# A change to a kernel

A Trainium2 kernel in raw Bass. Each change is traced through the code before it is run; then its result is given, and at the end why.

## The inputs

From the reference program:

~~~python
kernel_name = 'mk_adaln_ffn_d2_seqx_r4_9d24b6'
~~~

The reference program's inputs, by name, type and shape:

~~~text
x: float32 [128, 64, 1024]
itok_B_0_15: int32 [128]
itok_B_6_15: int32 [128]
L0_cond_weights: float32 [16, 64, 64]
L0_ffn_Wq: float32 [64, 1024]
L0_ffn_Wr: float32 [48, 64]
L0_ffn_aux_keys: float32 [256, 64]
L0_ffn_aux_values: float32 [256, 1024]
L0_ffn_Wvd: float32 [64, 1024]
L0_ffn_Wvu: float32 [1024, 64]
L0_ffn_Wu1: float32 [256, 1024]
L0_ffn_bu1: float32 [256]
L0_ffn_Wu2: float32 [1, 256]
L0_ffn_bu2: float32 [1]
L0_ffn_gate_w1: float32 []
L0_ffn_gate_bias: float32 []
L0_ffn_log_rel: float32 [256]
L1_cond_base_weight: float32 [1024, 1024]
L1_cond_base_bias: float32 [1024]
L1_cond_lora_A_w: float32 [32, 16, 1024]
L1_cond_lora_B_w: float32 [32, 1024, 16]
L1_ffn_W_base: float32 [1024, 1024]
L1_ffn_b_base: float32 [1024]
L1_ffn_enc0: float32 [32, 1024]
L1_ffn_enc1: float32 [8, 1024]
L1_ffn_coefs0: float32 [3, 1024, 32]
L1_ffn_coefs1: float32 [3, 1024, 8]
L1_ffn_mask0: bool [3, 1024, 32]
L1_ffn_mask1: bool [3, 1024, 8]
~~~

## The kernel

This version passes the check below. Parts that the changes do not touch are left out, as marked.

~~~python
from contextlib import ExitStack
import numpy as np
import concourse.bass as bass
from concourse import mybir
F32 = mybir.dt.float32
F32R = mybir.dt.float32r
F16 = mybir.dt.float16
BF16 = mybir.dt.bfloat16
I32 = mybir.dt.int32
U8 = mybir.dt.uint8
ALU = mybir.AluOpType
ACT = mybir.ActivationFunctionType
# ... lines 13 to 15 left out
NT = BATCH * CH // P
KC = HID // P
HALF = HID // 2
# ... lines 19 to 57 left out
def build(nc, t):
    with ExitStack() as top:
        def sem(name):
            return top.enter_context(nc.semaphore(name))
        def tile(stack, name, shape, dt=F32, side="left"):
            return stack.enter_context(nc.sbuf_tensor(name, shape, dt, side=side))
# ... lines 64 to 67 left out
        pair = [top.enter_context(nc.psum_tensor(f"pair{n}", [P, HID], F32)) for n in range(4)]
# ... lines 69 to 85 left out
        with ExitStack() as folding:
# ... lines 87 to 96 left out
            v["psum"] = pair[0:2]
# ... lines 98 to 102 left out
            setup = setup_stage(nc, t, g, v, f_, pair, sem, tile, folding)
# ... lines 104 to 122 left out
            fold = fold_stage(nc, t, g, v, f_, pair, sem, tile)
        early.close()
        f_["m16_lo"] = tile(top, "m16_lo", [P, 7, KC // 2, HALF], F16, side="right")
        with ExitStack() as running:
            main = main_stage(nc, t, g, v, f_, pair, sem, tile, running)
# ... lines 128 to 153 left out
def var_load(sp, t, g, v, n, slot):
    x_off = sp.snap(n * (P * HID)) if not isinstance(n, int) else n * P * HID
    used = sp.snap(n - (VSLOTS - 1)) if not isinstance(n, int) else n - (VSLOTS - 1)
    ids = [sp.value_load(g["cond_ids"][:, bass.ds(n * 2 + b, 1)], min_val=0, max_val=NCOND - 1)
           for b in range(2)]
    offs = [sp.snap(i * (CH * 4 * CH)) for i in ids]
# ... lines 160 to 169 left out
def var_hi(act, g, v, n, slot, s, turn):
# ... lines 171 to 176 left out
    act.copy(v["v_hi"][:, s, :], v["v_x"][:, slot, :]).then_inc(v["v_hi_ready"], 1)
def var_lo(pool, v, n, slot, s):
    ready = n + 1 if isinstance(n, int) else pool.snap(n + 1)
    pool.wait_ge(v["v_hi_ready"], ready)
# ... lines 181 to 191 left out
        last = product3(pe, out[:, c], w_hi, w_lo, v["v_hi"][:, s, c], v["v_lo"][:, s, c], True, True)
# ... lines 193 to 205 left out
LEFT, RIGHT = slice(0, HALF), slice(HALF, HID)
def setup_stage(nc, t, g, v, f_, pair, sem, tile, folding):
# ... lines 208 to 234 left out
    cs_ps, k_ps, z0 = pair[2], pair[3], pair[2]
    def cs_parts(cs):
        return ((cs[0:RENC, LEFT], cs_ps[0:RENC, LEFT]),
# ... lines 238 to 291 left out
    def scalar(act):
        def rows_high(n):
            var_hi(act, g, v, n, slot_of(n), n % 2, turn(n))
        def block_high(b):
            act.wait_ge(f_["raw_loaded"], 16 * b + 16)
            act.copy(f_["blk_hi"][:, b], f_["blk_raw"][:]).then_inc(f_["bhi_ready"], 1)
        def k_high(k):
            act.wait_ge(f_["k_sum_ready"], 2 * k + 2)
            act.copy(k_hi[:, k, :], kf[:, k, :]).then_inc(f_["k_hi_ready"], 1)
# ... lines 301 to 305 left out
        act.copy(w_kinds[:, :, 0, :], w_raw[:]).then_inc(s["w_hi_ready"], 1)
        act.wait_ge(s["w_plus_ready"], 1)
        act.copy(w_kinds[:, :, 2, :], w_plus[:]).then_inc(s["w_hi_ready"], 1)
        act.wait_ge(s["enc_in"], 16)
        act.copy(enc_hi[:], enc[:]).then_inc(s["enc_hi_ready"], 1)
# ... lines 311 to 337 left out
        act.copy(f_["bk_hi_sb"][:], z0[:]).then_inc(f_["evac_hi_ready"], 1)
    def gpsimd(pool):
        def k_low(k):
            pool.wait_ge(f_["k_hi_ready"], k + 1)
            pool.tensor_tensor(k_lo[:, k, RIGHT], kf[:, k, RIGHT], f(k_hi[:, k, RIGHT]), ALU.subtract
# ... lines 343 to 360 left out
    def tensor(pe):
        def cs_part(k):
            pe.wait_ge(s["wsum_ready"], 1)
            pe.wait_ge(fourier_in[k // 2], 16)
            for c in (LEFT, slice(HALF, HALF + 1)):
# ... lines 366 to 368 left out
        def k_chunk(k):
            e = slice(k * P, (k + 1) * P)
            for h, c in enumerate((LEFT, RIGHT)):
# ... lines 372 to 377 left out
        def first_block(k):
# ... lines 379 to 382 left out
            for c in (LEFT, RIGHT):
# ... lines 384 to 409 left out
    def vector(dve):
# ... lines 411 to 435 left out
        def k_sum(k):
            dve.wait_ge(wbase_in[k // 2], 16)
            for h, c in enumerate((LEFT, RIGHT)):
                dve.wait_ge(f_["k_mm_done"], 2 * k + h + 1)
                dve.tensor_tensor(kf[:, k, c], kf[:, k, c], k_ps[:, c], ALU.add).then_inc(f_["k_sum_ready"], 1)
        def k_low(k):
            dve.wait_ge(f_["k_hi_ready"], k + 1)
            dve.tensor_tensor(k_lo[:, k, LEFT], kf[:, k, LEFT], f(k_hi[:, k, LEFT]), ALU.subtract
# ... lines 444 to 480 left out
    return {"sp": sync, "act": scalar, "pool": gpsimd, "pe": tensor, "dve": vector}
def left_block(t, off):
    return bass.AP(t["left_blocks"].tensor, off, [[HID, P], [P, KC], [1, P]])
def fold_stage(nc, t, g, v, f_, pair, sem, tile):
# ... lines 485 to 488 left out
    zpair = pair[2:4]
# ... lines 490 to 504 left out
    def scalar(act):
        def block_hi(b, i):
            act.wait_ge(s["raw_loaded"], b * 16 + 16)
            act.copy(blk_hi[:, i], blk_raw[:]).then_inc(s["bhi_ready"], 1)
        def load_block(b):
            fixed = isinstance(b, int)
            act.wait_ge(s["blo_ready"], b if fixed else act.snap(b))
            act.dma_start(blk_raw[:], left_block(t, b * P * HID if fixed else act.snap(b * (P * HID)))
# ... lines 513 to 522 left out
        def one(b, i, evac, last=False, old_rows=False):
            row_hi(b, 1, i)
            if old_rows:
                store(b - 1)
# ... lines 527 to 541 left out
        def evac_m(b):
            def go(z):
                act.copy(m32[:, bass.ds(b - LBLK, 1), LEFT].rearrange("p a n -> p (a n)"), z[:, LEFT]
                         ).then_inc(s["evac_hi_ready"], 1)
            return go
        def evac_bk(b):
            def go(z):
                act.wait_ge(s["bk_stored"], b * 32)
                act.copy(bk_hi, z[:]).then_inc(s["evac_hi_ready"], 1)
            return go
        def store(b):
            act.wait_ge(s["banks_free"], b + 3)
            for part, src in (("bk_hi", bk_hi), ("bk_lo", bk_lo)):
                act.dma_start(t[part][b * P:(b + 1) * P, :], f(src)).then_inc(s["bk_stored"], 16)
# ... lines 556 to 577 left out
        for b in range(1, LBLK):
            one(b, b % 2, evac_bk(b), old_rows=True)
            if b == 1:
                act.wait_ge(g["wvu_in"], 16)
                act.copy(g["wvu_hi"][:], g["wvu_raw"][:]).then_inc(g["wvu_hi_ready"], 1)
        store(LBLK - 1)
# ... lines 584 to 595 left out
        def one(b, i, last=False):
# ... lines 597 to 635 left out
    def vector(dve):
        spacer = g["spacer"][:]
        def one(b, i, evac, beside=None):
            for q in range(PER):
# ... lines 640 to 644 left out
                if beside is not None:
# ... lines 646 to 658 left out
        def evac_m(b, bottom=False):
            def half(k, cols):
                return m32[:, bass.ds(k, 1), cols].rearrange("p a n -> p (a n)")
            def go(z):
                dve.tensor_reduce(g["m_max"][:, bass.ds(b - LBLK, 1)], z[:], AX.X, ALU.max,
                                  apply_absolute_value=True)
                if not bottom:
                    return dve.tensor_tensor(half(b - LBLK, RIGHT), z[:, RIGHT], half(b - LBLK, LEFT), ALU.subtract)
                dve.wait_ge(s["banks_free"], b - KC // 2 + 3)
                return dve.tensor_tensor(half(b - LBLK, RIGHT), z[:, RIGHT], half(b - LBLK - KC // 2, RIGHT),
# ... lines 669 to 686 left out
    return {"sp": sync, "act": scalar, "pool": gpsimd, "pe": tensor, "dve": vector}
def main_stage(nc, t, g, v, f_, pair, sem, tile, st):
    m32, m16_hi, m16_lo = f_["m32"], f_["m16_hi"], f_["m16_lo"]
    b = {}
    for name, shape, dt in (
# ... lines 692 to 696 left out
        ("out_sb", [P, 2, HID], F32),
# ... lines 698 to 722 left out
    def wu_raw():
        return b["out_sb"][:].rearrange("p a (g c) -> p (a g) c", c=KC * GRP)
# ... lines 725 to 743 left out
        return b["unscale"][:, weights, bass.ds(i, 1)]
    def x_stage(eng, i, stage):
        count = i * 2 + stage
        return count if isinstance(i, int) else eng.snap(count)
    HQ = (slice(2 * RANK, PAW), slice(0, HQW))
    LORA = (slice(0, 2 * RANK), slice(HQW, PAW))
    A_GROUP = (0, 2 + NUG + NQG)
    out_ps = pair[0]
    pm_ps = pair[1]
    pa_ps = pair[2][:, 0:HALF]
    mix_ps = pair[2][:, HALF:HID]
    score_ps = pair[3][:, 0:HALF]
    misc_ps = pair[3][:, HALF:HID]
    av_t = b["out_sb"][:].rearrange("p a (k n) -> p (a k) n", n=NSLOT)
    wvd_t = b["p1"][:].rearrange("p (k v) -> p k v", v=BOT)
    wvu_sum = b["p1"][:].rearrange("p (k n) -> p k n", n=P)
    keys, wr, wtw = b["u2"][:, 0:NSLOT], b["th"][0:RDIM, 0:2 * BOT], b["penalty"][0:BOT, 0:2 * BOT]
    router = (b["gelu"], b["penalty"])
    logrel = b["z2"][0:1, :]
    logrel_hi, logrel_lo = b["pa_hi"][0:1, 0, 0:NSLOT], b["pa_lo"][0:1, 0, 0:NSLOT]
    wa_split = a_even[:, 1, :].rearrange("p (l s r) -> p l s r", s=2, r=RANK)
    BLOCKS = B11, T1, B21, T2, T3, T4, B22 = range(7)
    SUMMED = (T3, T4, B22)
    HALVES = KC // 4
    UNITS = [(blk, j) for blk in (B11, T2, B21, T3, T1, T4, B22) for j in range(HALVES)]
    def m_block(blk, j):
        top, bottom = slice(2 * j, 2 * j + 2), slice(KC // 2 + 2 * j, KC // 2 + 2 * j + 2)
        if blk in (B11, T3):
            return m32[:, top, LEFT]
        if blk == T1:
            return m32[:, top, RIGHT]
        return m32[:, bottom, RIGHT] if blk in (T2, B22) else m32[:, bottom, LEFT]
    def m_out(part, blk, j):
        return part[:, blk, 2 * j:2 * j + 2, :]
    def m_units(blk, k):
        return UNITS.index((blk, k // 2)) + 1
    def a_part(i, part):
        whole = a_even[:, part, :] if i % 2 == 0 else a_odd[:, part, :]
        return whole.rearrange("p (k n) -> p k n", k=2)
    loaded = {n: [sem(f"{n}_loaded{p}") for p in range(2)] for n in ("xt", "bd", "wa", "lora")}
    moved = [sem(f"out_slot_moved{p}") for p in range(2)]
    names = ("router_in av_in a_hi_ready a_split wa_mm_done wa_ready wa_stored "
             "wtw_ready router_mm_done router_split logrel_placed vd_mm_done vd_ready "
             "sq_ready sq_mm_done powers_ready m16_hi_ready m16_lo_ready x16_lo_ready "
             "wq_in row_in const_cleared const_done const_hi_ready const_placed lvu_ready ln_ready lsum1_ready "
             "mean_done norm_ready wu_hi_ready wu_split cleared "
             "v_mm_ready wvu_summed va_ready vb_ready gates_ready m_chain t_ready "
             "prod_done sums_done p1_ready c_hi_ready c_lo_ready s_sums s_hi_ready s_lo_ready "
             "xhi_ready s1a_done mixq_done qt_done score_done et_done u_done ut_done "
             "h_done out_done pa_hi_ready pa_lo_ready "
             "q_split z_ready z2_ready arg_ready tanh_ready gelu_ready lsum_ready "
             "ltanh_ready unc_ready clipped unorm_ready gtanh_ready gated "
             "qt_ready top_chain logits_ready negmax_ready exp_ready rsum_ready "
             "scale_ready et_ready u_split ut_ready hhi_ready h_ready out_ready").split()
    s = {n: sem("m_" + n) for n in names}
    XPT = 16 * 3
    BPT = 16 * 2
    WPT = 16 * 2
    LPT = 16 * 6
    def sync(sp):
        def load_x(i, p):
            off = sp.snap(i * (P * HID)) if not isinstance(i, int) else i * P * HID
            used = sp.snap(i - 1) if not isinstance(i, int) else (i - 1 if i > 1 else 0)
            lora = [sp.value_load(g["lora_ids"][:, bass.ds(i * 2 + n, 1)], min_val=0,
                                  max_val=NLORA - 1) for n in range(2)]
            a_off = [sp.snap(c * (P * KC * RANK)) for c in lora]
            if known_positive(used):
                sp.wait_ge(s["s_lo_ready"], used)
            sp.dma_start(b["xt"][:, p, :], bass.AP(t["x_t"].tensor, off, [[HID, P], [1, HID]])
                         ).then_inc(loaded["xt"][p], 16)
            for n in range(2):
                sp.dma_start(b["a_raw"][:, p, n, :],
                             bass.AP(t["lora_a"].tensor, a_off[n], [[KC * RANK, P], [1, KC * RANK]])
                             ).then_inc(loaded["xt"][p], 16)
        def load_conditions(i, q):
            used = sp.snap(i - 3) if not isinstance(i, int) else i - 3
            cond = [sp.value_load(g["cond_ids"][:, bass.ds(i * 2 + n, 1)], min_val=0,
                                  max_val=NCOND - 1) for n in range(2)]
            w_off = [sp.snap(c * (CH * 4 * CH)) for c in cond]
            if known_positive(used):
                sp.wait_ge(s["out_done"], used)
            for n in range(2):
                rows = slice(n * CH, (n + 1) * CH)
                sp.dma_start(f(b["bd"][rows, q, :, rows]),
                             bass.AP(t["w_kinds"].tensor, w_off[n], [[4 * CH, CH], [CH, 4], [1, CH]])
                             ).then_inc(loaded["bd"][q % 2], 16)
        def load_wa(i, p):
            used = sp.snap(i - 1) if not isinstance(i, int) else i - 1
            lora = [sp.value_load(g["lora_ids"][:, bass.ds(i * 2 + n, 1)], min_val=0,
                                  max_val=NLORA - 1) for n in range(2)]
            wa_off = [sp.snap(c * (P * 2 * RANK)) for c in lora]
            if known_positive(used):
                sp.wait_ge(s["h_done"], used)
            for n in range(2):
                sp.dma_start(f(b["wa"][:, p, :, n, :]),
                             bass.AP(t["wa_split"].tensor, wa_off[n], [[2 * RANK, P], [RANK, 2], [1, RANK]])
                             ).then_inc(loaded["wa"][p], 16)
        def load_adapters(i, p):
            used = sp.snap(i - 1) if not isinstance(i, int) else i - 1
            lora = [sp.value_load(g["lora_ids"][:, bass.ds(i * 2 + n, 1)], min_val=0,
                                  max_val=NLORA - 1) for n in range(2)]
            bk_off = [sp.snap(c * (RANK * HID)) for c in lora]
            if known_positive(used):
                sp.wait_ge(s["out_done"], used)
            for n in range(2):
                bk_h = bass.AP(t["bk_hi"].tensor, bk_off[n], [[HID, RANK], [1, HID]])
                bk_l = bass.AP(t["bk_lo"].tensor, bk_off[n], [[HID, RANK], [1, HID]])
                for base, dst, src in ((BOT, "rhs_b", bk_h), (BOT + 2 * RANK, "rhs_b", bk_h),
# ... lines 852 to 860 stand in the diff
        sp.wait_ge(v["v_mm_done"], NT)
        sp.wait_ge(f_["c_chain"], 2 * KC + 1)
        sp.wait_ge(g["base_in"], 64)
        load_x(0, 0)
        sp.dma_start(wr, t["wr"]).then_inc(s["router_in"], 16)
        sp.dma_start(keys, t["keys_t"]).then_inc(s["router_in"], 16)
        sp.dma_start(logrel, t["log_rel"]).then_inc(s["router_in"], 16)
        for p in range(2):
            sp.dma_start(b["out_sb"][:, p, :], t["wu1_t"][:, p, :]).then_inc(moved[p], 16)
        sp.dma_start(b["probs"][:], t["wq_t"][:, 0:NSLOT]).then_inc(s["wq_in"], 16)
        sp.dma_start(b["logits"][:], t["wq_t"][:, NSLOT:]).then_inc(s["wq_in"], 16)
        sp.dma_start(b["gates"][:, 0:3], t["gate_params"]).then_inc(s["row_in"], 16)
        load_x(1, 1)
        sp.wait_ge(s["router_split"], 1)
        for row, src in ((BOT, logrel_hi), (BOT + 1, logrel_lo)):
            for h in range(2):
                sp.dma_start(f(b["router_b"][row:row + 1, h * NSLOT:(h + 1) * NSLOT]), f(src)
                             ).then_inc(s["logrel_placed"], 16)
        sp.wait_ge(s["cleared"], 1)
        load_conditions(0, 0)
        sp.dma_start(b["bu1"][:], t["bu1"]).then_inc(s["row_in"], 16)
        sp.dma_start(b["wu2"][:], t["wu2"]).then_inc(s["row_in"], 16)
        sp.wait_ge(s["const_placed"], 1)
        sp.dma_start(f(b["rhs_c"][2 * RANK:BOT + 1:BOT - 2 * RANK, 1, :]),
                     f(b["rhs_c"][2 * RANK:BOT + 1:BOT - 2 * RANK, 0, :])).then_inc(s["const_placed"], 16)
        sp.wait_ge(s["wu_split"], 1)
        sp.wait_ge(s["v_mm_ready"], 2)
        sp.dma_start(wvd_t, t["wvd_t"]).then_inc(s["av_in"], 16)
        sp.dma_start(av_t, t["av_t"]).then_inc(s["av_in"], 16)
        load_conditions(1, 1)
        sp.wait_ge(s["wa_ready"], 1)
        sp.dma_start(t["wa_split"].rearrange("l p s r -> p l s r"), f(wa_split)
                     ).then_inc(s["wa_stored"], 16)
        sp.wait_ge(s["wa_stored"], 16)
        load_wa(0, 0)
        load_wa(1, 1)
        load_x(2, 0)
        load_x(3, 1)
        for q in (2, 3):
            sp.wait_ge(s["mixq_done"], q - 1)
            load_conditions(q, q)
            load_wa(q, q % 2)
        load_x(4, 0)
        load_x(5, 1)
        sp.wait_ge(s["vb_ready"], 1)
        sp.wait_ge(s["const_cleared"], 1)
        sp.wait_ge(f_["bk_stored"], 32 * LBLK)
        load_adapters(0, 0)
        load_adapters(1, 1)
        def step(n, q):
            p = q % 2
            if p and (not isinstance(n, int) or n + 2 < NT):
                load_x(n + 1, 0)
            if not isinstance(n, int) or n < NT:
                load_conditions(n, q)
                load_wa(n, p)
            if p and (not isinstance(n, int) or n + 2 < NT):
# ... lines 918 to 924 stand in the diff
        for n in range(NT - 4, NT + 4):
            step(n, n % 4)
        for p in range(2):
            sp.wait_ge(moved[p], 16 * (NT // 2 + 1))
    def steps(eng, step):
        for n in range(4):
            step(n, n)
        with eng.Fori(0, NT // 4 - 2) as j:
            for q in range(4):
                step(j * 4 + (4 + q), q)
        for n in range(NT - 4, NT + 3):
            step(n, n % 4)
    def has_new(n):
        return not isinstance(n, int) or n < NT
    def has_mid(n):
# ... lines 940 to 945 stand in the diff
        return q % 2 == 0 and has_mid(n)
    def last_quarter(n, q):
        return q % 2 == 1 and has_old(n) and (not isinstance(n, int) or n <= NT + 1)
    def arrived(n, p, each):
        return (n - p) * (each // 2) + each
    def scalar(act):
        def split_x(i, q):
            p = q % 2
            act.wait_ge(loaded["xt"][p], arrived(i, p, XPT))
            act.activation(b["a_raw"][:, p], b["a_raw"][:, p], ACT.Identity, scale=A_SCALE)
            for half in range(2):
                rows = per_sample(b["xt"][:, p, :], half)
                last = act.activation(rows, rows, ACT.Identity, scale=x_scale(i, half))
            last.then_inc(s["xhi_ready"], 1)
            act.wait_ge(s["xhi_ready"], x_stage(act, i, 1))
            act.copy(lora_groups(p, 0), b["a_raw"][:, p])
            act.copy(x16[q][0][:], b["xt"][:, p, :]).then_inc(s["xhi_ready"], 1)
        def sums_high(n, q):
            act.wait_ge(s["s_sums"], n * 2 + 4)
            for slot in range(2):
                act.copy(s16[q // 2][0][:, slot, :], b["xt"][:, slot, :]).then_inc(s["s_hi_ready"], 1)
        def m_high(u):
            blk, j = UNITS[u]
            if blk >= T2:
                act.wait_ge(s["a_split"], blk - T2 + 1)
            if blk in SUMMED:
                act.wait_ge(s["t_ready"], 2 * SUMMED.index(blk) + j + 1)
            act.activation(m_out(m16_hi, blk, j), m_block(blk, j), ACT.Identity, scale=M_SCALE
                           ).then_inc(s["m16_hi_ready"], 1)
        def a_high(i):
            if i > 1:
                act.wait_ge(s["wa_mm_done"], i - 1)
            act.copy(a_part(i, 0), f_["a_all"][:, 2 * i:2 * i + 2, :]).then_inc(s["a_hi_ready"], 1)
        act.wait_ge(v["v_mm_done"], NT)
        act.wait_ge(f_["c_chain"], 2 * KC + 1)
        a_high(0)
        a_high(1)
        act.wait_ge(s["lvu_ready"], 1)
        act.activation(b["lv_ln"][:], b["lv_u"][:], ACT.Ln).then_inc(s["ln_ready"], 1)
        act.wait_ge(s["const_done"], 1)
        act.wait_ge(s["const_cleared"], 1)
        for row in (2 * RANK, BOT):
            last = act.copy(b["rhs_c"][row:row + 1, 0, :], pm_ps[row:row + 1, :])
        last.then_inc(s["const_hi_ready"], 1)
        act.wait_ge(s["powers_ready"], 1)
        m_high(0)
        m_high(1)
        a_high(2)
        a_high(3)
        split_x(0, 0)
        for p in range(2):
            act.wait_ge(moved[p], 16)
        act.activation(wu_groups(0), wu_raw(), ACT.Identity, scale=HQ_SCALE).then_inc(s["wu_hi_ready"], 1)
        act.wait_ge(s["wq_in"], 32)
        act.activation(wq_groups(0, 0), wq_raw(0), ACT.Identity, scale=HQ_SCALE)
        act.activation(wq_groups(1, 0), wq_raw(1), ACT.Identity, scale=HQ_SCALE).then_inc(s["wu_hi_ready"], 1)
        m_high(2)
        m_high(3)
        split_x(1, 1)
        act.wait_ge(s["logrel_placed"], 64)
# ... lines 1006 to 1012 stand in the diff
                act.activation(pm_hi[0][:, RIGHT], u2[:], ACT.Identity, scale=unscale(n - 3)
                               ).then_inc(s["c_hi_ready"], 1)
            if has_mid(n):
                mq = (q - 1) % 4
                act.wait_ge(s["ut_done"], n)
                act.copy(b["lhs_a"][:, mq, :], misc_ps[:, 0:P])
                act.copy(b["lhs_b"][0:BOT, mq, :], misc_ps[0:BOT, 0:P]).then_inc(s["ut_ready"], 1)
            if has_new(n):
                act.wait_ge(s["s1a_done"], n + 1)
                for cols, weights in ((HQ[p], 1), (LORA[p], 2)):
                    last = act.activation(b["pa_hi"][:, p, cols], pa_ps[:, cols], ACT.Identity,
                                          scale=unscale(n, weights))
                last.then_inc(s["pa_hi_ready"], 1)
            if isinstance(n, int) and n == 0:
                m_high(4)
                m_high(5)
            if p == 1 and (not isinstance(n, int) or 1 < n < NT - 2):
                split_x(n + 1, (q + 1) % 4)
            if p == 0 and (not isinstance(n, int) or 2 < n < NT):
# ... lines 1032 to 1039 stand in the diff
                act.copy(b["q_b"][0:BOT, :], misc_ps[0:BOT, 0:P]).then_inc(s["qt_ready"], 1)
                act.wait_ge(s["z_ready"], n + 1)
                act.activation(b["z2"][:], b["z"][:], ACT.Square, scale=0.044715 ** 0.5
                               ).then_inc(s["z2_ready"], 1)
            if first_part(n, q):
                act.wait_ge(s["prod_done"], n * 4 - 3)
                act.copy(p1[:], pm_ps[:, LEFT]).then_inc(s["p1_ready"], 2)
            if isinstance(n, int) and n == 1:
                act.wait_ge(s["wa_stored"], 16)
                split_x(2, 2)
                m_high(8)
            if isinstance(n, int) and n == 2:
                m_high(12)
                m_high(13)
            if has_new(n):
                act.wait_ge(s["arg_ready"], n + 1)
                act.activation(b["th"][:], b["arg"][:], ACT.Tanh, scale=TANH_C
                               ).then_inc(s["tanh_ready"], 1)
            if p == 1 and (not isinstance(n, int) or n + 2 < NT):
                split_x(n + 2, (q + 2) % 4)
            if has_new(n):
                act.wait_ge(s["negmax_ready"], n + 1)
                act.activation(b["probs"][:], b["logits"][:], ACT.Exp, bias=c1(NEGMAX),
                               accum_out=c1(ESUM)).then_inc(s["exp_ready"], 1)
                if isinstance(n, int) and n == 0:
                    act.wait_ge(s["gates_ready"], 1)
                act.wait_ge(s["lsum_ready"], n + 1)
                act.activation(c1(LTANH), c1(LSUM), ACT.Tanh, scale=0.25, bias=b["gates"][:, 3:4]
                               ).then_inc(s["ltanh_ready"], 1)
                if isinstance(n, int) and n == 0:
                    act.wait_ge(s["norm_ready"], 1)
                act.wait_ge(s["ltanh_ready"], n + 1)
                act.activation(c1(UNC), c1(LTANH), ACT.Identity, scale=1.25,
                               bias=g["norm_var"][:, bass.ds(n, 1)]).then_inc(s["unc_ready"], 1)
            if first_part(n, q):
                act.wait_ge(s["prod_done"], n * 4 - 1)
                act.activation(pm_hi[0][:, LEFT], pm_ps[:, LEFT], ACT.Identity, scale=unscale(n - 1)
                               ).then_inc(s["c_hi_ready"], 1)
            if second_part(n, q):
                if isinstance(n, int) and n == 2:
                    act.wait_ge(s["m16_lo_ready"], len(UNITS))
                act.wait_ge(s["sums_done"], n * 3 - 2)
                act.activation(pm_hi[1][:, RIGHT], c22[:], ACT.Identity, scale=unscale(n - 1)
                               ).then_inc(s["c_hi_ready"], 1)
            if isinstance(n, int) and n == 0:
                act.wait_ge(s["wa_mm_done"], KC // 2)
                sums_high(0, 0)
            if has_new(n):
                act.wait_ge(s["et_done"], n + 1)
                act.copy(b["e_t"][:].rearrange("p c n -> p (c n)"), misc_ps[:, P:3 * P]
# ... lines 1090 to 1093 left out
            if second_part(n, q):
                act.wait_ge(s["sums_done"], n * 3 - 1)
                act.copy(col[0:1, 14:15], g["ones"][0:1, 0:1])
                act.activation(pm_hi[1][:, LEFT], u3[:], ACT.Identity, scale=unscale(n - 1)
# ... lines 1098 to 1105 left out
            if isinstance(n, int) and n == 2:
# ... lines 1107 to 1109 left out
                act.copy(b["rhs_a"][:], out_ps[:]).then_inc(s["va_ready"], 1)
        steps(act, step)
    def gpsimd(pool):
# ... lines 1113 to 1118 left out
        def t_sums(blk):
            for j in range(HALVES):
# ... lines 1121 to 1124 left out
                elif blk == T4:
# ... lines 1126 to 1131 left out
        def split_x(i, q):
# ... lines 1133 to 1135 left out
            for cols in (LEFT, RIGHT):
                last = pool.tensor_tensor(x16[q][1][:, cols], b["xt"][:, p, cols], x16[q][0][:, cols], ALU.subtract)
            last.then_inc(s["x16_lo_ready"], 1)
        def sums(n):
            a1, a2, c1_, c2 = (b["xt"][:, slot, cols] for slot in range(2) for cols in (LEFT, RIGHT))
            done = n * 2 if isinstance(n, int) else pool.snap(n * 2)
# ... lines 1142 to 1149 left out
        def sums_low(n, q):
            for slot in range(2):
                pool.wait_ge(s["s_hi_ready"], n + slot + 1)
                for cols in (LEFT, RIGHT):
# ... lines 1154 to 1180 left out
    def tensor(pe):
        def v_chunks(ks):
            for k in ks:
# ... lines 1184 to 1187 left out
                if k < KC // 2:
                    for c in (LEFT, RIGHT):
                        last = pe.matmul(out_ps[:, c], g["wvu_raw"][:, k, :], m32[:, k, LEFT],
# ... lines 1191 to 1194 left out
                pe.matmul(out_ps[:, LEFT], g["wvu_raw"][:, k, :], m32[:, k, LEFT], start=False, stop=(k == KC - 1))
                pe.matmul(out_ps[:, RIGHT], wvu_sum[:, k - KC // 2, :], m32[:, k - KC // 2, RIGHT],
                          start=False, stop=False)
                last = pe.matmul(out_ps[:, RIGHT], g["wvu_raw"][:, k, :], m32[:, k, RIGHT],
# ... lines 1199 to 1254 left out
        def adapter(n, q):
            o, mq = (q - 1) % 2, (q - 1) % 4
            pe.wait_ge(s["ut_ready"], n)
            pe.wait_ge(loaded["wa"][o], arrived(n - 1, o, WPT))
# ... lines 1259 to 1264 left out
            pe.matmul(lo_ps, b["wa"][0:BOT, o, 1].rearrange("p n r -> p (n r)"), b["lhs_b"][0:BOT, mq, :],
                      start=False, stop=True).then_inc(s["h_done"], 1)
        def query_t(n):
# ... lines 1268 to 1270 left out
            if known_positive(n):
                pe.wait_ge(s["h_ready"], n)
# ... lines 1273 to 1290 left out
        def product_unit(left, blk, bank, k, begin, end, first):
# ... lines 1292 to 1296 left out
            return product3(pe, pm_ps[:, bank], hi[:, cols], lo[:, cols], m16_hi[:, blk, k, :], m16_lo[:, blk, k, :],
                            begin and k == 0, end and k == KC // 2 - 1, skip=True)
        def halves_of(pair_tile):
            return [[part[:, side] for part in pair_tile] for side in (LEFT, RIGHT)]
        def product_first(n, q):
# ... lines 1302 to 1307 left out
            else:
                pe.wait_ge(s["sums_done"], n * 3 - 3)
            for k in range(KC // 2):
                last = product_unit(a1, B11, LEFT, k, True, True, first)
                yield
            last.then_inc(s["prod_done"], 1)
            pe.wait_ge(s["s_lo_ready"], n)
            for k in range(KC // 2):
                last = product_unit(s2, T2, RIGHT, k, True, True, first)
                yield
            last.then_inc(s["prod_done"], 1)
            pe.wait_ge(s["p1_ready"], n + 1)
            for k in range(KC // 2):
                last = product_unit(a2, B21, LEFT, k, False, True, first)
                yield
            last.then_inc(s["prod_done"], 1)
            pe.wait_ge(s["sums_done"], n * 3 - 2)
            pe.wait_ge(s["s_lo_ready"], n + 1)
            for k in range(KC // 4):
                product_unit(s3, T3, RIGHT, k, False, True, first)
                yield
        def product_second(n, q):
            _, b2 = halves_of(x16[(q - 1) % 4])
            s3, s1 = halves_of([part[:, 1, :] for part in s16[(q - 2) % 4 // 2]])
            _, s4 = halves_of([part[:, 0, :] for part in s16[(q - 2) % 4 // 2]])
            first = isinstance(n, int) and n == 2
            for k in range(KC // 4, KC // 2):
                last = product_unit(s3, T3, RIGHT, k, False, True, first)
                yield
            last.then_inc(s["prod_done"], 1)
            pe.wait_ge(s["sums_done"], n * 3 - 4)
            for k in range(KC // 2):
                last = product_unit(s1, T1, LEFT, k, True, True, first)
                yield
            last.then_inc(s["prod_done"], 1)
            pe.wait_ge(s["sums_done"], n * 3 - 3)
            for k in range(KC // 2):
                last = product_unit(b2, T4, RIGHT, k, True, True, first)
                yield
            last.then_inc(s["prod_done"], 1)
            pe.wait_ge(s["sums_done"], n * 3 - 2)
            for k in range(KC // 2):
                last = product_unit(s4, B22, LEFT, k, False, True, first)
                if k == KC // 2 - 1:
                    last.then_inc(s["prod_done"], 2)
# ... lines 1353 to 1359 stand in the diff
                if known_positive(n):
                    pe.wait_ge(s["pa_lo_ready"], n)
            for k in range(KC):
                if has_new(n):
                    x_h, x_l = (part[:, k * P:(k + 1) * P] for part in x16[q])
                    g0 = 2 * p
                    n_h, n_l = (b["narrow"][:, g0:g0 + 2 + NUG + NQG, part, k, :] for part in range(2))
                    last = product3(pe, pa_ps[:, 0:PAW], x_h, x_l, n_h, n_l, k == 0, k == KC - 1)
                    if k == KC - 1:
                        last.then_inc(s["s1a_done"], 1)
                    if start and k == KC - 1:
                        wa_chunks(3)
                if not has_mid(n):
                    continue
                if one and k == 2:
                    probs_t(0)
                    pe.wait_ge(s["vd_ready"], 1)
                if k == (5 if one else 2):
                    aux(n)
# ... lines 1379 to 1387 stand in the diff
                w_h, w_l = b["bd"][:, oq, 2, :], b["bd"][:, oq, 3, :]
# ... lines 1389 to 1406 stand in the diff
                pe.wait_ge(s["pa_lo_ready"], n + 1)
                if known_positive(n):
                    pe.wait_ge(s["z_ready"], n)
                product3(pe, mix_ps[:, 0:HQW], b["bd"][:, q, 0, :], b["bd"][:, q, 1, :],
                         b["pa_hi"][:, p, HQ[p]], b["pa_lo"][:, p, HQ[p]],
                         True, True).then_inc(s["mixq_done"], 1)
            if one:
                adapter(n, q)
            if start:
                pe.wait_ge(s["lsum1_ready"], 1)
                pe.wait_ge(s["router_split"], 2)
                pe.matmul(score_ps[:, 0:1], g["ones"][:], b["mean"][:, 0:1], start=True, stop=True
                          ).then_inc(s["mean_done"], 1)
                value_operand(0, range(KC // 2))
                query_t(0)
                value_operand(0, range(KC // 2, KC))
                scores(0)
                value_operand(1, range(KC))
                return
            units = product_first(n, q) if p else product_second(n, q)
            if not (first_part(n, q) or second_part(n, q)):
                return
            for done, _ in enumerate(units, start=1):
                if not has_new(n):
                    continue
                if done == 2:
                    query_t(n)
                if done == 6:
                    scores(n)
                if done == 13:
                    probs_t(n)
        steps(pe, step)
    def vector(dve):
        spacer = g["spacer"][:]
        chain = [0]
        def link(ins):
            chain[0] += 1
            ins.then_inc(s["m_chain"], 1)
            dve.wait_ge(s["m_chain"], chain[0])
        def a_low(i):
            dve.wait_ge(s["a_hi_ready"], i + 1)
            dve.tensor_tensor(a_part(i, 1), f_["a_all"][:, 2 * i:2 * i + 2, :], f(a_part(i, 0)), ALU.subtract
                              ).then_inc(s["a_split"], 1)
        def m_low(u):
            blk, j = UNITS[u]
# ... lines 1452 to 1522 left out
        dve.tensor_copy(b["router_a"][:, halves[0]], router[0][:])
        link(dve.tensor_copy(b["router_a"][:, halves[1]], router[1][:]))
        for h in range(2):
            last = dve.tensor_tensor(b["router_b"][0:BOT, halves[h]], router[h][0:BOT, :],
                                     f(b["router_a"][0:BOT, halves[h]]), ALU.subtract)
        last.then_inc(s["router_split"], 1)
        def wa_low():
            dve.wait_ge(s["wa_mm_done"], KC // 2)
            wa3 = misc_ps.rearrange("p (l r) -> p l r", r=RANK)
            link(dve.tensor_copy(wa_split[:, :, 0, :], wa3))
            dve.tensor_tensor(wa_split[:, :, 1, :], wa3, f(wa_split[:, :, 0, :]), ALU.subtract
                              ).then_inc(s["wa_ready"], 1)
        def row_constants():
            dve.wait_ge(s["row_in"], 48)
            dve.tensor_scalar(b["gates"][:, 3:6], b["gates"][:, 0:3], 0.5, None, ALU.mult
                              ).then_inc(s["gates_ready"], 1)
            dve.memset(f(b["q_b"][BOT:P, :]), 1.0)
            dve.memset(f(b["lhs_c"][:]), 1.0)
        def v_low(p):
            return dve.tensor_tensor(b["rhs_b"][0:BOT, p, :], out_ps[0:BOT, :], f(b["rhs_a"][0:BOT, :]), ALU.subtract)
        def variance_norm():
            dve.wait_ge(s["mean_done"], 1)
            link(dve.tensor_scalar(b["mean"][:, 1:2], score_ps[:, 0:1], 1.0 / (NT * P), 1e-6, ALU.mult, ALU.add))
            link(dve.reciprocal(b["mean"][:, 2:3], b["mean"][:, 1:2]))
            link(dve.tensor_scalar(b["lv_num"][:], b["lv_log"][:], b["mean"][:, 2:3], 0.5, ALU.mult, ALU.mult))
            dve.tensor_scalar(g["norm_var"][:], b["lv_num"][:], 1.25, None, ALU.add
                              ).then_inc(s["norm_ready"], 1)
        def low_part(n, slot, cols, src):
            return dve.scalar_tensor_tensor(pm_lo[slot][:, cols], src, unscale(n), f(pm_hi[slot][:, cols]),
                                            ALU.mult, ALU.subtract)
        def step(n, q):
            p = q % 2
            start, one = isinstance(n, int) and n == 0, isinstance(n, int) and n == 1
            if last_quarter(n, q):
                dve.wait_ge(s["prod_done"], n * 4 - 4)
                dve.tensor_tensor(u2[:], pm_ps[:, LEFT], u2[:], ALU.add).then_inc(s["sums_done"], 1)
            if has_mid(n):
                u_ps = misc_ps[:, 3 * P:3 * P + BOT]
                dve.wait_ge(s["u_done"], n)
                dve.wait_ge(s["scale_ready"], n)
                dve.tensor_scalar(b["u_sb"][:, 0:BOT], u_ps, c1(SCALE), None, ALU.mult
                                  ).then_inc(s["u_split"], 1)
                dve.wait_ge(s["u_split"], n * 2 - 1)
                dve.scalar_tensor_tensor(b["u_sb"][:, BOT:], u_ps, c1(SCALE), f(b["u_sb"][:, 0:BOT]),
                                         ALU.mult, ALU.subtract).then_inc(s["u_split"], 1)
# ... lines 1568 to 1573 stand in the diff
                    last = dve.scalar_tensor_tensor(b["pa_lo"][:, p, cols], pa_ps[:, cols], unscale(n, weights),
                                                    f(b["pa_hi"][:, p, cols]), ALU.mult, ALU.subtract)
                last.then_inc(s["pa_lo_ready"], 1)
            if start:
                wa_low()
                row_constants()
            if one:
                m_low(6)
            if isinstance(n, int) and n == 2:
                m_low(9)
            if has_mid(n):
                mq = (q - 1) % 4
                dve.wait_ge(s["h_done"], n)
                h_ps = misc_ps[0:2 * RANK, P:2 * P]
                dve.tensor_tensor(b["lhs_c"][0:2 * RANK, mq, :], h_ps, g["lora_mask"][:], ALU.mult
                                  ).then_inc(s["hhi_ready"], 1)
                dve.tensor_tensor(b["lhs_b"][BOT:BOT + 2 * RANK, mq, :], h_ps, g["lora_mask"][:], ALU.mult)
                dve.wait_ge(s["hhi_ready"], n)
                for half in range(2):
                    cols = slice(half * CH, (half + 1) * CH)
                    last = dve.scalar_tensor_tensor(b["lhs_b"][BOT + 2 * RANK:, mq, cols], h_ps[:, cols],
                                                    g["lora_mask"][:, half * CH:half * CH + 1],
                                                    f(b["lhs_c"][0:2 * RANK, mq, cols]), ALU.mult, ALU.subtract)
                last.then_inc(s["h_ready"], 1)
            if has_new(n):
                q_ps = mix_ps[:, NUNC:NUNC + BOT]
                dve.wait_ge(s["mixq_done"], n + 1)
                dve.tensor_copy(b["query"][:, 0:BOT], q_ps).then_inc(s["q_split"], 1)
                dve.wait_ge(s["q_split"], n * 2 + 1)
                dve.tensor_tensor(b["query"][:, BOT:], q_ps, f(b["query"][:, 0:BOT]), ALU.subtract
                                  ).then_inc(s["q_split"], 1)
                dve.tensor_tensor(b["z"][:], mix_ps[:, 0:NUNC], b["bu1"][:], ALU.add
                                  ).then_inc(s["z_ready"], 1)
            if start:
                variance_norm()
                m_low(2)
                m_low(3)
            if one:
                m_low(7)
            if isinstance(n, int) and n == 2:
                m_low(10)
                m_low(11)
            if has_new(n):
                dve.wait_ge(s["z2_ready"], n + 1)
                dve.scalar_tensor_tensor(b["arg"][:], b["z2"][:], 1.0, b["z"][:], ALU.add, ALU.mult
                                         ).then_inc(s["arg_ready"], 1)
            if second_part(n, q):
# ... lines 1621 to 1624 left out
                dve.tensor_tensor(u3[:], pm_ps[:, RIGHT], p1[:], ALU.add).then_inc(s["sums_done"], 1)
# ... lines 1626 to 1634 left out
            if second_part(n, q):
                dve.wait_ge(s["prod_done"], n * 4 - 3)
                dve.wait_ge(s["sums_done"], n * 3 - 3)
                dve.tensor_tensor(c22[:], pm_ps[:, LEFT], u3[:], ALU.add).then_inc(s["sums_done"], 1)
# ... lines 1639 to 1662 left out
            if first_part(n, q):
                dve.wait_ge(s["prod_done"], n * 4 - 2)
                dve.wait_ge(s["p1_ready"], n + 1)
                dve.tensor_tensor(u2[:], pm_ps[:, RIGHT], p1[:], ALU.add).then_inc(s["sums_done"], 1)
            if second_part(n, q):
                dve.wait_ge(s["prod_done"], n * 4 - 2)
                dve.tensor_tensor(u3[:], u3[:], pm_ps[:, RIGHT], ALU.subtract).then_inc(s["sums_done"], 1)
# ... lines 1670 to 1686 left out
            if first_part(n, q):
                dve.wait_ge(s["c_hi_ready"], n * 2 - 1)
                low_part(n - 1, 0, LEFT, pm_ps[:, LEFT]).then_inc(s["sums_done"], 1)
            if second_part(n, q):
                dve.wait_ge(s["c_hi_ready"], n * 2 - 2)
                low_part(n - 1, 1, RIGHT, c22[:]).then_inc(s["c_lo_ready"], 1)
# ... lines 1693 to 1701 left out
            if second_part(n, q):
                dve.wait_ge(s["c_hi_ready"], n * 2 - 1)
                low_part(n - 1, 1, LEFT, u3[:]).then_inc(s["c_lo_ready"], 1)
# ... lines 1705 to 1709 left out
    return {"sp": sync, "act": scalar, "pool": gpsimd, "pe": tensor, "dve": vector}
# ... lines 1711 to 1786 left out
~~~

## The check

Each version is built for the chip and then run in the instruction-level simulator with its race detector on. The run must end, and the outputs must be finite and agree with the reference within bounds. A version can fail by a data race, a semaphore race, a deadlock, NaN or inf, wrong values, a read of memory that it has not written, or a refusal by the build. The simulator fills memory that was never written with NaN and refuses most reads of bytes that still belong to an earlier tile.

## Change 1, to the kernel above

~~~diff
--- before.py
+++ after.py
@@ -852,9 +852,10 @@
                                        (0, "rhs_c", bk_l)):
                     r0 = base + n * RANK
                     sp.dma_start(f(b[dst][r0:r0 + RANK, p, :]), src).then_inc(loaded["lora"][p], 16)
-        def store(j, p):
+        def store(j, p, ready=None):
             off = sp.snap(j * (P * HID)) if not isinstance(j, int) else j * P * HID
-            ready = sp.snap(j + 1) if not isinstance(j, int) else j + 1
+            if ready is None:
+                ready = sp.snap(j + 1) if not isinstance(j, int) else j + 1
             sp.wait_ge(s["out_ready"], ready)
             sp.dma_start(bass.AP(t["out"].tensor, off, [[HID, P], [1, HID]]), b["out_sb"][:, p, :]
                          ).then_inc(moved[p], 16)
@@ -918,7 +919,10 @@
                 load_x(n + 2, 1)
             if not isinstance(n, int) or n - 2 < NT:
                 load_adapters(n - 2, p)
-            store(n - 4, p)
+            if isinstance(n, int) and n > NT + 1:
+                store(old_tile(n - 1), 1 - p, {NT + 2: NT - 1, NT + 3: NT + 1}[n])
+            else:
+                store(n - 4, p)
         with sp.Fori(0, NT // 4 - 2) as j:
             for q in range(4):
                 step(j * 4 + (4 + q), q)
@@ -940,6 +944,12 @@
         return not isinstance(n, int) or 0 < n <= NT
     def has_old(n):
         return not isinstance(n, int) or n > 2
+    def old_tile(n):
+        return 2 * NT - n if isinstance(n, int) and n > NT else n - 3
+    def old_slot(n, q):
+        return old_tile(n) % 2 if isinstance(n, int) else 1 - q % 2
+    def last_one(n):
+        return isinstance(n, int) and n == NT + 2
     def first_part(n, q):
         return q % 2 == 1 and has_new(n)
     def second_part(n, q):
@@ -1006,7 +1016,7 @@
         act.wait_ge(s["powers_ready"], 2)
         def step(n, q):
             p = q % 2
-            o = 1 - p
+            o = old_slot(n, q)
             if last_quarter(n, q):
                 act.wait_ge(s["sums_done"], n * 3 - 3)
                 act.copy(col[0:1, 14:15], g["ones"][0:1, 0:1])
@@ -1032,8 +1042,11 @@
                 sums_high(n, q)
             if has_old(n):
                 act.wait_ge(s["out_done"], n - 2)
-                act.wait_ge(moved[o], arrived(n - 3, o, 16))
-                act.copy(b["out_sb"][:, o, :], out_ps[:]).then_inc(s["out_ready"], 1)
+                act.wait_ge(moved[o], arrived(old_tile(n), o, 16))
+                if last_one(n):
+                    act.copy(b["out_sb"][:, o, LEFT], pair[2][:, LEFT]).then_inc(s["out_ready"], 1)
+                else:
+                    act.copy(b["out_sb"][:, o, :], out_ps[:]).then_inc(s["out_ready"], 1)
             if has_new(n):
                 act.wait_ge(s["qt_done"], n + 1)
                 act.copy(b["q_a"][:], misc_ps[:, 0:P])
@@ -1353,7 +1366,9 @@
                 yield
         def step(n, q):
             p = q % 2
-            o, oq = 1 - p, (q - 3) % 4
+            o = old_slot(n, q)
+            oq = old_tile(n) % 4 if isinstance(n, int) else (q - 3) % 4
+            bank = pair[2] if last_one(n) else out_ps
             start, one = isinstance(n, int) and n == 0, isinstance(n, int) and n == 1
             if has_new(n):
                 pe.wait_ge(s["x16_lo_ready"], n + 1)
@@ -1379,9 +1394,14 @@
                 if k == (7 if one else 6):
                     aux_t(n)
             if has_old(n):
-                if p:
-                    pe.wait_ge(s["c_lo_ready"], n * 2 - 2)
-                if not isinstance(n, int) or n > 3:
+                if last_one(n):
+                    pe.wait_ge(s["c_lo_ready"], NT * 2)
+                elif p:
+                    pe.wait_ge(s["c_lo_ready"], NT * 2 - 2 if isinstance(n, int) and n > NT else n * 2 - 2)
+                if last_one(n):
+                    pe.wait_ge(s["pa_lo_ready"], NT)
+                    pe.wait_ge(s["z_ready"], NT)
+                elif not isinstance(n, int) or n > 3:
                     pe.wait_ge(s["out_ready"], n - 3)
                 else:
                     pe.wait_ge(s["vb_ready"], 1)
@@ -1389,18 +1409,18 @@
                 cs = [LEFT, RIGHT]
                 for lhs, rhs, begin in ((w_h, pm_hi, True), (w_h, pm_lo, False), (w_l, pm_hi, False)):
                     for c in cs:
-                        pe.matmul(out_ps[:, c], lhs, rhs[o][:, c], start=begin, stop=False)
+                        pe.matmul(bank[:, c], lhs, rhs[o][:, c], start=begin, stop=False)
             if has_mid(n) and not one:
                 adapter(n, q)
             if has_old(n):
-                pe.wait_ge(s["h_ready"], n - 2)
-                pe.wait_ge(loaded["lora"][o], arrived(n - 3, o, LPT))
+                pe.wait_ge(s["h_ready"], old_tile(n) + 1)
+                pe.wait_ge(loaded["lora"][o], arrived(old_tile(n), o, LPT))
                 nc_rows = BOT + 1
                 for lhs, rhs, end in ((b["lhs_a"][:, oq, :], b["rhs_a"][:], False),
                                       (b["lhs_b"][:, oq, :], b["rhs_b"][:, o, :], False),
                                       (b["lhs_c"][0:nc_rows, oq, :], b["rhs_c"][0:nc_rows, o, :], True)):
                     for c in cs:
-                        last = pe.matmul(out_ps[:, c], lhs, rhs[:, c], start=False, stop=end)
+                        last = pe.matmul(bank[:, c], lhs, rhs[:, c], start=False, stop=end)
                 last.then_inc(s["out_done"], 1)
             if has_new(n):
                 pe.wait_ge(loaded["bd"][p], arrived(n, p, BPT))
@@ -1568,6 +1588,10 @@
             if last_quarter(n, q):
                 dve.wait_ge(s["c_hi_ready"], n * 2 - 2)
                 low_part(n - 3, 0, RIGHT, u2[:]).then_inc(s["c_lo_ready"], 2)
+            if last_one(n):
+                dve.wait_ge(s["out_done"], NT)
+                dve.wait_ge(moved[0], arrived(old_tile(n), 0, 16))
+                dve.tensor_copy(b["out_sb"][:, 0, RIGHT], pair[2][:, RIGHT]).then_inc(s["out_ready"], 1)
             if has_new(n):
                 dve.wait_ge(s["pa_hi_ready"], n + 1)
                 for cols, weights in ((HQ[p], 1), (LORA[p], 2)):
~~~

### Trace

1. The hunks, in order.
- `store` gains a `ready` argument. It touches the wait on `out_ready`.
- Sync `step`: for int n > NT+1 it stores `old_tile(n - 1)` from slot 1-p, with thresholds NT-1 and NT+1.
- New helpers `old_tile`, `old_slot` and `last_one`.
- ACT: `o = old_slot(n, q)`. The output copy uses `moved[o]` of the new tile, and on the last step it copies only LEFT, from `pair[2]`.
- PE: `o`, `oq` and `bank`; waits on `c_lo_ready`, `pa_lo_ready`, `z_ready`, `h_ready` and `loaded["lora"]`. Output matmuls go to `bank`, and the last step has no `out_ready` wait.
- DVE: on the last step it copies the RIGHT half of `pair[2]` to `out_sb` slot 0 and increments `out_ready`.

2. Tile order. `old_tile` gives n-3 up to n=NT, so n=NT is tile NT-3. n=NT+1 gives NT-1, and n=NT+2 gives NT-2. The Fori over NT//4 with four slots makes NT a multiple of 4, so NT-1 is slot 1 and NT-2 is slot 0. `old_slot` returns 1, then 0. `oq` becomes 3, then 2, which matches `load_conditions(n, q)` and `mq`. Every tile is visited once. For register n both helpers fall back to the old expressions.

3. Is `pm_hi/pm_lo[1]` of tile NT-1 complete when step NT+1 reads it? DVE increments `c_lo_ready` twice in each `second_part` and by 2 in each `last_quarter`. Through `second_part` of n=NT that is NT/2 times 2, plus (NT/2-1) times 2, or 2NT-2. PE waits exactly `NT * 2 - 2`. The `last_quarter` at n=NT+1 brings it to 2NT, and the last step waits `NT * 2`. All increments come from DVE in program order. DVE's waits on `c_hi_ready` carry the ACT writes too. Both operands are ready.

4. Are the other operands of tile NT-1 ready at step NT+1? `h_ready` is waited to NT. The adapter of tile NT-1 runs at n=NT, and DVE's `last.then_inc(s["h_ready"], 1)` there makes NT. `load_adapters(NT-1, 1)` is issued in sync step NT+1 after `out_done` NT-2, which is tile NT-3 at PE step NT. It precedes `store(NT-3, 1)` and needs nothing later, so there is no cycle. `arrived(NT-1, 1, LPT)` counts exactly the loads of that slot. For tile NT-2, `h_ready` NT-1 and lora slot 0 were met earlier.

5. May PE overwrite `pair[2]` on the last step? `pa_ps` is its LEFT half and `mix_ps` its RIGHT half. The last `s1a` product is at n=NT-1. ACT reads it before `pa_hi_ready`, and DVE reads it after that, up to `pa_lo_ready` NT. `mix_ps` is read by the two `query` operations and then by the `z` addition, which raises `z_ready` to NT. The added waits cover both halves. The first matmul on each half has `start=begin` true, so old written bits do no harm. Other users in left-out lines cannot be checked.

6. Do ACT and DVE collide while evacuating `pair[2]`? `pair` is four [P, HID] F32 tensors. LEFT and RIGHT have been separate matmul outputs throughout, so each fits one 2 KiB bank, and four pairs of two banks fill the eight. The Trainium skill, on PSUM, puts collisions at bank and quadrant. ACT reads one bank and DVE the other, after `out_done` NT. Both engines may read PSUM and write SBUF. No conflict.

7. `moved` thresholds. Tile NT-1 on slot 1: (NT-2)*8+16 = 8NT. The initial 16 plus NT/2-1 stores (tiles 1 to NT-3) is 8NT. Slot 0 for tile NT-2: the same 8NT after the store of NT-4. The final wait is 16*(NT/2+1), which is reached once both last stores run.

8. `out_ready` now has two producers. ACT's copy of tile NT-3 brings it to NT-2. ACT's step NT+1 copy of tile NT-1 should bring it to NT-1. At step NT+2 ACT and DVE add one each, reaching NT+1. Sync step NT+2 does `store(NT-1, 1, NT-1)`, and sync step NT+3 does `store(NT-2, 0, NT+1)`. The last threshold needs all increments and is sound. Can the NT-1 threshold be met by DVE instead of by ACT's copy of tile NT-1?

9. DVE's path to its increment: `dve.wait_ge(s["out_done"], NT)` and `moved[0]` at 8NT. The latter depends on the store of NT-4, not on tile NT-1. `out_done` NT comes from PE step NT+2. Before it, PE waits `c_lo_ready` 2NT, `pa_lo_ready`, `z_ready`, `h_ready` and lora. The `elif` arm with `out_ready` n-3, which would have waited for the preceding copy, is skipped for `last_one`. PE step NT+1 waits only `out_ready` NT-2, which is tile NT-3.

10. Does `c_lo_ready` 2NT order ACT's copy first? It follows DVE's wait on `c_hi_ready` 2NT. ACT raises that in its `last_quarter` block, earlier in step NT+1 than `act.copy(b["out_sb"][:, o, :], out_ps[:])`. After it ACT still waits for `out_done` NT-1 and `moved[1]` 8NT, the latter being the completion of the store of NT-3. Neither PE nor DVE observes ACT after that copy.

11. So one legal schedule has `out_ready` at NT-2, ACT held at `moved[1]` or in its copy, PE finishing the last tile in `pair[2]`, and DVE incrementing to NT-1. Sync's wait opens, and the DMA reads `out_sb` slot 1 before ACT has written tile NT-1. In normal timing the eighteen output matmuls probably give ACT time, so values may come out right, yet no wait establishes it. The two increments are unordered from different engines, and the wait for NT-1 can be met by either.

12. Deadlock check on the tail: DVE has nothing that PE needs after its `out_done` wait, ACT step NT+2 waits only `out_done` NT and `moved[0]`, and sync waits on counts that are reached. It ends.

13. Reordering, operands, banks and totals close. What remains is the `out_ready` threshold NT-1 in sync step NT+2, reachable by DVE's new increment without ACT's copy of tile NT-1. Its consequence would be a data race on `out_sb` slot 1, but the ambiguous wait is the cause and would be met first. The forecast is a semaphore race.

Verdict before the run: it fails with a semaphore race (chance of passing: 9 in 100).

### Result

The version failed with a semaphore race.

~~~text
SemaphoreRace: DVE (I-8345) increments semaphore 254:m_out_ready from 64 to 65 and is not ordered after SP (I-2445)'s wait for it >= 63, which can be met by Activation (I-3727) (incremented it to 63) and also by this update: on hardware the wait may pass after either.
~~~

## Trying a fix

Steps 8 to 11 found it: SP's wait for 63 is `store(NT-1, 1, NT-1)`, Activation's increment to 63 is tile NT-1's copy, and DVE's 64 to 65 is the new `tensor_copy`. DVE must wait for that copy before incrementing; no new semaphore is needed.

~~~diff
--- before.py
+++ after.py
@@ -1591,4 +1591,5 @@
             if last_one(n):
                 dve.wait_ge(s["out_done"], NT)
+                dve.wait_ge(s["out_ready"], NT - 1)
                 dve.wait_ge(moved[0], arrived(old_tile(n), 0, 16))
                 dve.tensor_copy(b["out_sb"][:, 0, RIGHT], pair[2][:, RIGHT]).then_inc(s["out_ready"], 1)
~~~

DVE's increment now follows the increment to 63 that SP counted, and ACT's later one follows it in ACT's own order. The final wait for 65 still needs every increment. No cycle appears: ACT's copy of tile NT-1 needs `out_done` NT-1 and the store of tile NT-3, neither of which needs DVE's last copy. The remaining risk is a hidden fault around the reused `pair[2]` in left-out lines. Chance of passing: 90 in 100.

The patched version passed the check.

The run confirms that DVE's wait for `out_ready` NT-1 removes the race and that the tail still ends; the patched version was not run on a chip. The patch cures the fault. It gives up only the overlap of DVE's RIGHT copy with ACT's copy of tile NT-1. "DVE must wait for that copy" is too strong: an own semaphore for DVE's increment, awaited before the last store, would also separate the counts.

## Why change 1 failed

For a wait for at least a count, an increment that it did not count is safe when ordered after the wait or after the increments that it counted. The message reports the missing order; the second way is settled from the tools' source, and the patch uses it.

In the kernel before change 1, the only printed line that raises `out_ready` is ACT's copy, so the counts followed one engine's order.

A chip could be harmed: its engines synchronise only through semaphores (the Trainium skill, the architecture page), so slot 1 could be stored before tile 63 is copied.

The trace in hindsight. The forecast was right. Step 8 asked the deciding question, and steps 9 to 11 answered it by following DVE's waits back through PE without meeting ACT's copy of tile NT-1.

Step 11 is false at "the eighteen output matmuls": the last step issues 3 x 2 on `pm_hi`/`pm_lo` and 3 x 2 on the `lhs_a`, `lhs_b`, `lhs_c` operands, so twelve. Its remark that ACT would probably have time is a guess.

Step 5 left other users of `pair[2]` open because lines are left out; the patched version keeps that reuse and passed, which supports it in the simulator only.

To carry over. When a change gives a counted semaphore a second producing engine, check every threshold on it: each increment, old or new, that a wait does not count and that could meet it in place of one it counts must be ordered after that wait, or after the increments that the wait counts. Check this above all where the same change drops a wait on that semaphore.
